# A change to a kernel

A Trainium2 kernel in raw Bass. Each change is traced through the code before it is run; then its result is given, and at the end why.

## The inputs

From the reference program:

~~~python
kernel_name = 'mk_audio_tower_d1_tok_audfeat512_r4_f575de'
~~~

The reference program's inputs, by name, type and shape:

~~~text
x: float32 [64, 256, 128]
L0_tok_W: float32 [128, 640]
L0_tok_b: float32 [128]
L0_tok_gamma: float32 [128]
L0_tok_beta: float32 [128]
L0_attn_pos_emb: float32 [1, 511, 128]
L0_attn_Wq: float32 [128, 128]
L0_attn_bq: float32 [128]
L0_attn_Wk: float32 [128, 128]
L0_attn_bk: float32 [128]
L0_attn_Wv: float32 [128, 128]
L0_attn_bv: float32 [128]
L0_attn_Wp: float32 [128, 128]
L0_attn_bp: float32 [128]
L0_attn_Wo: float32 [128, 128]
L0_attn_bo: float32 [128]
L0_attn_pos_bias_u: float32 [8, 16]
L0_attn_pos_bias_v: float32 [8, 16]
L0_ffn_Wa: float32 [3, 160, 160]
L0_ffn_ba: float32 [3, 160]
L0_ffn_Ws: float32 [3, 160, 160]
L0_ffn_bs: float32 [3, 160]
~~~

## The kernel

This version passes the check below. Parts that the changes do not touch are left out, as marked.

~~~python
import concourse.bass as bass
from concourse import mybir
from concourse.alu_op_type import AluOpType as ALU
from contextlib import ExitStack
F32 = mybir.dt.float32
BF16 = mybir.dt.bfloat16
ACT = mybir.ActivationFunctionType
AX_X = mybir.AxisListType.X
PARTS = 128
QUERY_PART = (0, 0, 1, 1, 0, 2)
KEY_PART = (0, 1, 0, 1, 2, 0)
SLOTS = len(QUERY_PART)
EPS = 1e-5
def wait(engine, semaphore, value):
    if not (isinstance(value, int) and value <= 0):
        engine.wait_ge(semaphore, value)
def dram(ap, offset, pattern):
    return bass.AP(tensor=ap.tensor, offset=offset, ap=pattern)
class Shapes:
    def __init__(self, x, conv_w, pos_emb, pos_bias_u):
        self.B, self.S, self.D = x.shape
        self.CONTEXT = conv_w.shape[1] // self.D
        self.T = self.S - self.CONTEXT + 1
        self.P = pos_emb.shape[1]
        self.H, self.DK = pos_bias_u.shape
        self.TT = self.T // 2
        self.QT = self.T // 4
        self.J0 = PARTS
        self.J1 = self.T - PARTS
        self.PAIRS = self.B // 2
        self.ROW = self.B * self.T
        self.VW = self.DK + 1
        self.PW = 512
        assert self.D == PARTS and self.H * self.DK == self.D and self.T == 252 and self.B == 64
def build(nc, x, tok_w, tok_b, tok_gamma, tok_beta, pos_emb, wq, bq, wk, bk, wv, bv, wp, bp, wo, bo, bias_u, bias_v,
          out):
    s = Shapes(x, tok_w, pos_emb, bias_u)
    scratch = {
        "q": nc.dram_tensor("scratch_q", [SLOTS * PARTS, s.ROW], BF16, kind="Internal").ap(),
        "k": nc.dram_tensor("scratch_k", [SLOTS * PARTS, s.ROW], BF16, kind="Internal").ap(),
        "p": nc.dram_tensor("scratch_p", [SLOTS * PARTS, s.PW], BF16, kind="Internal").ap(),
        "c": nc.dram_tensor("scratch_c", [3, s.H * s.PW], BF16, kind="Internal").ap(),
        "v": nc.dram_tensor("scratch_v", [s.H * PARTS, s.B * 2 * s.VW], F32, kind="Internal").ap(),
        "h": nc.dram_tensor("scratch_h", [2 * s.TT, s.B * s.D], F32, kind="Internal").ap(),
        "o": nc.dram_tensor("scratch_o", [s.H * 2 * s.B // 16 * PARTS, 4 * s.TT], F32, kind="Internal").ap(),
    }
    with ExitStack() as ctx:
        ident = ctx.enter_context(nc.sbuf_tensor("ident", [PARTS, PARTS], F32))
        ones = ctx.enter_context(nc.sbuf_tensor("ones", [PARTS, PARTS], F32))
        eps = ctx.enter_context(nc.sbuf_tensor("eps", [PARTS, 1], F32))
        zeros = ctx.enter_context(nc.sbuf_tensor("zeros", [PARTS, 1], F32))
        with ExitStack() as early:
            y = early.enter_context(nc.sbuf_tensor("y", [PARTS, s.ROW], F32))
            norm = early.enter_context(nc.sbuf_tensor("norm", [PARTS, 8], F32))
            conv_block(nc, s, x, tok_w, tok_b, tok_gamma, tok_beta, ident, ones, eps, zeros, y, norm)
            project_block(nc, s, pos_emb, wq, bq, wk, bk, wv, bv, wp, bp, bias_u, bias_v, ident, ones, eps, zeros, y, norm,
                          scratch)
        attend_block(nc, s, ident, scratch)
        finish_block(nc, s, wo, bo, ident, ones, eps, zeros, scratch, out)
def opener(nc, ctx):
    def sb(name, shape, dt=F32):
        return ctx.enter_context(nc.sbuf_tensor(name, shape, dt))
    def ps(name, shape=(PARTS, 512), dt=F32):
        return ctx.enter_context(nc.psum_tensor(name, list(shape), dt))
    def sem(name):
        return ctx.enter_context(nc.semaphore(name))
    return sb, ps, sem
def conv_block(nc, s, x, tok_w, tok_b, tok_gamma, tok_beta, ident, ones, eps, zeros, y, norm):
    U = 4
    STEPS = s.PAIRS // U
    NT = 2 * s.T
    with ExitStack() as ctx:
        sb, ps, sem = opener(nc, ctx)
# ... lines 74 to 83 left out
        const_set = sem("const_set")
# ... lines 85 to 100 left out
        def _(sp):
            sp.dma_start(w_in[:, :], tok_w).then_inc(w_loaded, 16)
            for i, v in enumerate((tok_b, tok_gamma, tok_beta)):
                sp.dma_start(vec[:, i:i + 1], v.rearrange("(p a) -> p a", a=1)).then_inc(vec_loaded, 16)
            def step(k):
                for u in range(U):
                    n = U * k + u
                    wait(sp, x_transposed, n - U + 1)
                    sp.dma_start(x_in[:, u, :].rearrange("p (a c) -> p a c", a=4),
                                 dram(x, 2 * s.S * s.D * n, [[s.D, PARTS], [PARTS * s.D, 4], [1, s.D]]))\
                      .then_inc(x_loaded[u], 16)
            step(0)
            with sp.Fori(1, STEPS) as k:
                step(k)
        @block.gpsimd
        def _(pool):
            nc.gpsimd.memset(ident[:, :], 0.0).then_inc(const_set, 1)
            nc.gpsimd.memset(ones[:, :], 1.0).then_inc(const_set, 1)
            nc.gpsimd.memset(eps[:, :], EPS).then_inc(const_set, 1)
            nc.gpsimd.memset(zeros[:, :], 0.0).then_inc(const_set, 1)
            pool.wait_ge(const_set, 4)
            nc.gpsimd.affine_select(out=ident[:, :], in_=ident[:, :], compare_op=ALU.not_equal, fill=1.0, base=0,
                                    pattern=[[-1, PARTS]], channel_multiplier=1).then_inc(ident_ready, 1)
# ... lines 124 to 150 left out
            def step(k):
                for u in range(U):
                    transpose_x(u, k)
                    if not (isinstance(k, int) and k == 0 and u == 0):
                        convolve((u - 1) % U, U * k + u - 1)
# ... lines 156 to 161 left out
        def _(act):
            act.wait_ge(w_transposed, 2)
            nc.scalar.activation(w_t[:, 0:4, :].rearrange("p a c -> p (a c)"), w_p[0][:, :], ACT.Copy)\
              .then_inc(w_copied, 1)
            nc.scalar.activation(w_t[:, 4, :], w_p[1][:, 0:PARTS], ACT.Copy).then_inc(w_copied, 1)
            act.wait_ge(vec_loaded, 48)
            def copy_x(u, n):
                act.wait_ge(x_transposed, n + 1)
                wait(act, y_ready, n - 1)
                nc.scalar.activation(x_t[:, u % 2, :], x_tp[u % 2][:, :], ACT.Copy).then_inc(x_copied, 1)
            def copy_y(u, n):
                act.wait_ge(y_ready, n + 1)
                nc.scalar.activation(y[:, bass.ds(NT * n, NT)], y_p[u % 2][:, 0:NT], ACT.Identity,
                                     bias=vec[:, 0:1]).then_inc(y_copied, 1)
            def step(k):
                for u in range(U):
                    copy_x(u, U * k + u)
                    if not (isinstance(k, int) and k == 0 and u == 0):
                        copy_y((u - 1) % U, U * k + u - 1)
            step(0)
            with act.Fori(1, STEPS) as k:
                step(k)
            copy_y(U - 1, s.PAIRS - 1)
            act.wait_ge(moments_ready, 1)
            act.wait_ge(const_set, 4)
            nc.scalar.activation(mv[:, 2:3], mv[:, 1:2], ACT.Sqrt, bias=eps[:, 0:1]).then_inc(std_ready, 1)
        @block.vector
        def _(dve):
            with dve.Fori(0, s.PAIRS) as n:
                dve.wait_ge(y_copied, n + 1)
                nc.vector.bn_stats(stats[:, bass.ds(n, 1), :].rearrange("p a b -> p (a b)"),
                                   y[:, bass.ds(NT * n, NT)]).then_inc(stats_done, 1)
            dve.wait_ge(stats_done, s.PAIRS)
            nc.vector.bn_aggr(mv[:, 0:2], stats[:, :, :].rearrange("p a b -> p (a b)")).then_inc(moments_ready, 1)
            dve.wait_ge(std_ready, 1)
            nc.vector.reciprocal(mv[:, 4:5], mv[:, 2:3]).then_inc(norm_step, 1)
            dve.wait_ge(norm_step, 1)
            dve.wait_ge(vec_loaded, 48)
            nc.vector.tensor_tensor(norm[:, 0:1], mv[:, 4:5], vec[:, 1:2], ALU.mult).then_inc(norm_step, 1)
            dve.wait_ge(norm_step, 2)
            nc.vector.tensor_tensor(mv[:, 3:4], mv[:, 0:1], norm[:, 0:1], ALU.mult).then_inc(norm_step, 1)
            dve.wait_ge(norm_step, 3)
            nc.vector.tensor_tensor(norm[:, 1:2], vec[:, 2:3], mv[:, 3:4], ALU.subtract)
def project_block(nc, s, pos_emb, wq, bq, wk, bk, wv, bv, wp, bp, bias_u, bias_v, ident, ones, eps, zeros, y, norm, scratch):
    U = 4
    STEPS = s.PAIRS // U
    NT = 2 * s.T
    GB = 4
    SCALE = float(s.DK) ** -0.5
    with ExitStack() as ctx:
        sb, ps, sem = opener(nc, ctx)
# ... lines 213 to 245 left out
        pos_loaded = sem("pos_loaded")
# ... lines 247 to 277 left out
        STORES = 2 * SLOTS + 1
        block = ctx.enter_context(nc.Block())
        @block.sync
        def _(sp):
            for i, w in enumerate((wq, wk, wv, wp)):
                sp.dma_start(w_qkvp[:, i, :], w).then_inc(w_loaded, 16)
            for i, v in enumerate((bq, bk, bp)):
                sp.dma_start(vec[:, i:i + 1], v.rearrange("(p a) -> p a", a=1)).then_inc(w_loaded, 16)
            for i, v in enumerate((bias_u, bias_v)):
                sp.dma_start(vec[:, 3 + i:4 + i], dram(v, 0, [[1, PARTS], [1, 1]])).then_inc(w_loaded, 16)
            sp.dma_start(bv_row[0:1, :].rearrange("p (a c) -> p a c", a=4), dram(bv, 0, [[s.D, 1], [0, 4], [1, s.D]]))\
              .then_inc(w_loaded, 16)
            for a in range(4):
                rows = min(PARTS, s.P - PARTS * a)
                sp.dma_start(pos_in[0:rows, a, :], pos_emb[0, PARTS * a:PARTS * a + rows, :]).then_inc(pos_loaded, 16)
            sp.wait_ge(bias_cut, 1)
            for part in range(3):
                sp.dma_start(bv_stack[part:part + 1, :], bv_parts[0:1, part, :]).then_inc(bias_stacked, 16)
            sp.wait_ge(pos_cut, 2)
            for slot in range(SLOTS):
                sp.dma_start(dram(scratch["p"], s.PW * slot, [[s.PW * SLOTS, PARTS], [1, s.PW]]),
                             pos_parts[:, KEY_PART[slot], :]).then_inc(tables_stored, 16)
            for part in range(3):
                sp.dma_start(dram(scratch["c"], s.H * s.PW * part, [[s.PW, s.H], [1, s.PW]]),
                             c_parts[:, part, :]).then_inc(tables_stored, 16)
            def store_h(u, k):
                n = U * k + u
                sp.wait_ge(h_copied, n + 1)
                sp.dma_start(dram(scratch["h"], 2 * s.D * n,
                                  [[s.B * s.D, s.TT], [s.TT * s.B * s.D, 2], [1, 2 * s.D]]),
                             h_sb[:, u, :, :].rearrange("p (a b) c -> p a (b c)", a=2)).then_inc(h_stored[u], 16)
            def store_group(i, k):
                n = U * k + 2 * i + 1
                b0 = GB * (2 * k + i)
                sp.wait_ge(q_step, 4 * (n + 1))
                for slot in range(SLOTS):
                    sp.dma_start(dram(scratch["q"], b0 * s.TT + s.ROW * slot,
                                      [[s.ROW * SLOTS, PARTS], [s.B * s.TT, 2], [1, GB * s.TT]]),
                                 q_parts[:, i, QUERY_PART[slot], :, :]).then_inc(qkv_stored[i], 16)
                sp.wait_ge(k_step, 3 * (n + 1))
                for slot in range(SLOTS):
                    sp.dma_start(dram(scratch["k"], b0 * s.T + s.ROW * slot,
                                      [[s.ROW * SLOTS, PARTS], [1, GB * s.T]]),
                                 k_parts[:, i, KEY_PART[slot], :]).then_inc(qkv_stored[i], 16)
                sp.wait_ge(v_copied, 2 * (n + 1))
                sp.dma_start(dram(scratch["v"], b0 * 2 * s.VW,
                                  [[s.B * 2 * s.VW, PARTS], [PARTS * s.B * 2 * s.VW, s.H], [1, GB * 2 * s.VW]]),
                             v_sb[:, i, :, :, :, :].rearrange("p h b j c -> p h (b j c)")).then_inc(qkv_stored[i], 16)
            def step(k):
                for u in range(U):
                    store_h(u, k)
                    if u % 2 and not (isinstance(k, int) and k == 0):
                        store_group(u // 2, k - 1)
            step(0)
            with sp.Fori(1, STEPS) as k:
                step(k)
            for i in range(2):
                store_group(i, STEPS - 1)
            sp.wait_ge(tables_stored, 16 * (SLOTS + 3))
            for u in range(U):
                sp.wait_ge(h_stored[u], 16 * STEPS)
            for i in range(2):
                sp.wait_ge(qkv_stored[i], 16 * STORES * STEPS)
        @block.gpsimd
        def _(pool):
            nc.gpsimd.memset(head_mask[:, :], 1.0).then_inc(pool_set, 1)
            pool.wait_ge(pool_set, 1)
            nc.gpsimd.affine_select(out=head_mask[:, :], in_=head_mask[:, :], compare_op=ALU.is_ge, fill=0.0, base=0,
                                    pattern=[[-s.DK, s.H]], channel_multiplier=1).then_inc(pool_set, 1)
            pool.wait_ge(pool_set, 2)
            nc.gpsimd.affine_select(out=head_mask[:, :], in_=head_mask[:, :], compare_op=ALU.is_ge, fill=0.0,
                                    base=s.DK - 1, pattern=[[s.DK, s.H]], channel_multiplier=-1)\
              .then_inc(pool_set, 1)
            nc.gpsimd.memset(v_sb[:, :, :, :, :, :], 0.0).then_inc(pool_set, 1)
            pool.wait_ge(pool_set, 4)
            nc.gpsimd.memset(v_sb[:, :, :, :, :, s.DK:s.VW], 1.0).then_inc(pool_set, 1)
            pool.wait_ge(pool_set, 5)
            def cut_keys(u, k):
                n = U * k + u
                pool.wait_ge(k_biased, n + 1)
                left, zero = k_f[:, u % 2, :], zeros[:, :].to_broadcast([PARTS, NT])
                part = [k_parts[:, u // 2, j, NT * (u % 2):NT * (u % 2 + 1)] for j in range(3)]
                nc.gpsimd.tensor_tensor(left, left, part[0], ALU.subtract).then_inc(k_step, 1)
                pool.wait_ge(k_step, 3 * n + 1)
                nc.gpsimd.tensor_tensor(part[1], left, zero, ALU.add).then_inc(k_step, 1)
                pool.wait_ge(k_step, 3 * n + 2)
                nc.gpsimd.tensor_tensor(part[2], left, part[1], ALU.subtract).then_inc(k_step, 1)
            for u in range(U):
                cut_keys(u, 0)
            with pool.Fori(1, STEPS) as k:
                for u in range(U):
                    cut_keys(u, k)
        @block.tensor
        def _(pe):
            pe.wait_ge(pos_loaded, 64)
            for a in range(4):
                rows = min(PARTS, s.P - PARTS * a)
# ... lines 375 to 423 left out
            def step(k):
                for u in range(U):
                    n = U * k + u
                    turn_h(u, n)
                    if not (isinstance(k, int) and n < 2):
                        turn_xn((u - 2) % U, n - 2)
                    if not (isinstance(k, int) and n < 3):
                        project((u - 3) % U, n - 3)
# ... lines 432 to 440 left out
        def _(act):
# ... lines 442 to 466 left out
            def copy_qkv(u, k):
# ... lines 468 to 485 left out
                for j, keys in enumerate((s.J0, s.J1)):
                    nc.scalar.activation(dst[0:keys, :, :, j, :], src[0:keys, j, :, :, :], ACT.Copy)\
                      .then_inc(v_copied, 1)
            def step(k, last=False):
                for u in range(U):
                    n = U * k + u
                    if not (last and u == U - 1):
                        make_h((u + 1) % U, n + 1)
                    copy_h(u, k)
                    if not (isinstance(k, int) and n < 1):
                        deviation((u - 1) % U, n - 1)
                    if not (isinstance(k, int) and n < 2):
                        copy_xn((u - 2) % U, n - 2)
                    if not (isinstance(k, int) and n < 3):
                        copy_qkv((u - 3) % U, k if u >= 3 else k - 1)
# ... lines 501 to 515 left out
        def _(dve):
            dve.wait_ge(w_loaded, 160)
            nc.vector.tensor_scalar(vec[:, 5:6], vec[:, 0:1], vec[:, 3:4], SCALE, ALU.add, ALU.mult).then_inc(setup, 1)
            nc.vector.tensor_scalar(vec[:, 6:7], vec[:, 4:5], vec[:, 3:4], SCALE, ALU.subtract, ALU.mult)\
              .then_inc(setup, 1)
            nc.vector.memset(pos_f[:, s.P:s.PW], 0.0).then_inc(setup, 1)
            dve.wait_ge(setup, 3)
            dve.wait_ge(pool_set, 3)
            nc.vector.tensor_scalar(vu_block[:, :], head_mask[:, :], vec[:, 6:7], None, ALU.mult).then_inc(vu_ready, 1)
            nc.vector.memset(c_f[:, s.P:s.PW], 0.0).then_inc(setup, 1)
            dve.wait_ge(c_ready, 1)
            nc.vector.tensor_copy(c_f[:, 0:s.P], k_p[0:s.H, 0:s.P]).then_inc(setup, 1)
# ... lines 528 to 531 left out
            for full, left, part, cut in ((bv_row, bv_row, bv_parts, bias_cut), (c_f, c_f, c_parts, pos_cut),
                                          (pos_f, pos_r, pos_parts, pos_cut)):
                nc.vector.tensor_copy(part[:, 0, :], full[:, :]).then_inc(setup, 1)
                dve.wait_ge(setup, done + 1)
                nc.vector.tensor_tensor(left[:, :], full[:, :], part[:, 0, :], ALU.subtract).then_inc(setup, 1)
                dve.wait_ge(setup, done + 2)
                nc.vector.tensor_copy(part[:, 1, :], left[:, :]).then_inc(setup, 1)
                dve.wait_ge(setup, done + 3)
                nc.vector.tensor_tensor(part[:, 2, :], left[:, :], part[:, 1, :], ALU.subtract).then_inc(cut, 1)
                done += 3
            def stats_of(u, n):
# ... lines 543 to 546 left out
            def invert(u, n):
                dve.wait_ge(std_ready, n + 1)
                nc.vector.reciprocal(rstd[:, u, :], std[:, u, :]).then_inc(rstd_ready, 1)
# ... lines 550 to 560 left out
            def cut_queries(u, k):
# ... lines 562 to 566 left out
                part = [q_parts[:, u // 2, j, :, :].rearrange("p a (b t) -> p b a t", b=GB)
                        [:, 2 * (u % 2):2 * (u % 2) + 2, :, :] for j in range(3)]
                nc.vector.tensor_copy(part[0], left).then_inc(q_step, 1)
                dve.wait_ge(q_step, 4 * n + 1)
                nc.vector.tensor_tensor(left, left, part[0], ALU.subtract).then_inc(q_step, 1)
                dve.wait_ge(q_step, 4 * n + 2)
                nc.vector.tensor_copy(part[1], left).then_inc(q_step, 1)
                dve.wait_ge(q_step, 4 * n + 3)
                nc.vector.tensor_tensor(part[2], left, part[1], ALU.subtract).then_inc(q_step, 1)
            def step(k):
                for u in range(U):
                    n = U * k + u
                    stats_of(u, n)
                    dve.wait_ge(stats_done, n + 1)
                    if isinstance(k, int) and n < 1:
                        moments(u)
                    else:
                        invert((u - 1) % U, n - 1)
                        moments(u)
                        normalise((u - 1) % U, n - 1)
                    if not (isinstance(k, int) and n < 4):
                        cut_queries(u, k - 1)
            step(0)
            step(1)
            with dve.Fori(2, STEPS) as k:
                step(k)
            invert(U - 1, s.PAIRS - 1)
# ... lines 594 to 596 left out
def attend_block(nc, s, ident, scratch):
    UNITS = 2 * s.H
    ITERS = 4
    G = UNITS * ITERS
    IB = s.B // ITERS
    NP = IB // 2
    HALF = IB // 2
    CT = 7
    CHUNKS = s.QT // CT
    CN = CT * s.B
    UROW = s.B * s.T
    STACK = SLOTS * s.DK
    CROWS = STACK + 3
    EW = 256
    AHEAD = ITERS + 1
    BESIDE = (((ITERS, 4),), ((ITERS, 5),), ((ITERS, 6),), ((ITERS, 7), (ITERS, 8)),
              ((AHEAD, 0),), ((AHEAD, 1),), ((AHEAD, 2),), ((AHEAD, 3),))
    assert CHUNKS == 9 and NP == len(BESIDE)
    with ExitStack() as ctx:
        sb, ps, sem = opener(nc, ctx)
        pos = sb("pos", [CROWS, 2 * s.PW], BF16)
        q_all = sb("q_all", [CROWS, 2 * s.B * s.TT], BF16)
        bd_t = sb("bd_t", [PARTS, 2 * UROW])
        bd_in = sb("bd_in", [PARTS, 2, HALF, 2, s.TT])
        q_in = sb("q_in", [STACK, 2, HALF, s.TT], BF16)
        k_in = sb("k_in", [STACK, 2, HALF, s.T], BF16)
        v_in = sb("v_in", [PARTS, 2, HALF, 2, s.VW])
        neg_max = sb("neg_max", [s.TT, 4, 2])
        e_sb = sb("e_sb", [s.TT, 2, 2, EW])
        e_t = sb("e_t", [PARTS, 4, 2 * s.T])
        o_sb = sb("o_sb", [PARTS, IB // 4, s.TT])
        bd_p = [ps(f"bd_p{i}") for i in range(3)]
        s_p = [ps(f"s_p{i}") for i in range(2)]
        e_p = [ps(f"e_p{i}") for i in range(2)]
        o_p = ps("o_p")
        const_set = sem("const_set3")
        pos_loaded = sem("pos_loaded3")
        q_all_loaded = sem("q_all_loaded")
        bd_ready = sem("bd_ready")
        bd_copied = sem("bd_copied")
        in_loaded = [sem(f"in_loaded{i}") for i in range(2)]
        v_loaded = [sem(f"v_loaded{i}") for i in range(2)]
        s_ready = sem("s_ready")
        max_ready = sem("max_ready")
        exp_done = sem("exp_done")
        e_turned = sem("e_turned")
        e_copied = sem("e_copied")
        o_ready = sem("o_ready")
        o_cleared = sem("o_cleared")
        o_copied = sem("o_copied")
# ... lines 647 to 649 left out
        def _(sp):
            def load_half(g, half):
                unit, head = g // ITERS, g // (2 * ITERS)
                b0 = (g % ITERS) * IB + half * HALF
                wait(sp, s_ready, NP * (g - 1) + NP // 2 * (half + 1))
                sp.wait_ge(bd_copied, CHUNKS * ITERS * (unit + 1))
                sp.dma_start(bd_in[:, half, :, :, :].rearrange("p b j t -> p (b j t)"),
                             bd_t[:, bass.ds((unit % 2) * UROW + b0 * s.T, HALF * s.T)]).then_inc(in_loaded[half], 16)
                sp.dma_start(q_in[:, half, :, :].rearrange("p b t -> p (b t)"),
                             dram(scratch["q"], head * STACK * s.ROW + (unit % 2) * s.B * s.TT + b0 * s.TT,
                                  [[s.ROW, STACK], [1, HALF * s.TT]]))\
                  .then_inc(in_loaded[half], 16)
                sp.dma_start(k_in[:, half, :, :].rearrange("p b t -> p (b t)"),
                             dram(scratch["k"], head * STACK * s.ROW + b0 * s.T, [[s.ROW, STACK], [1, HALF * s.T]]))\
                  .then_inc(in_loaded[half], 16)
            def load_values(g, half):
                head = g // (2 * ITERS)
                b0 = (g % ITERS) * IB + half * HALF
                wait(sp, o_ready, NP // 2 * (g - 1) + NP // 4 * (half + 1))
                sp.dma_start(v_in[:, half, :, :, :].rearrange("p b j c -> p (b j c)"),
                             dram(scratch["v"], head * PARTS * s.B * 2 * s.VW + b0 * 2 * s.VW,
                                  [[s.B * 2 * s.VW, PARTS], [1, HALF * 2 * s.VW]])).then_inc(v_loaded[half], 16)
            def store_o(g):
                sp.wait_ge(o_copied, g + 1)
                row = IB // 4 * s.TT
                sp.dma_start(dram(scratch["o"], g * PARTS * row, [[row, PARTS], [1, row]]),
                             o_sb[:, :, :].rearrange("p m t -> p (m t)")).then_inc(o_stored, 16)
            load_half(0, 0)
            load_values(0, 0)
            load_half(0, 1)
            load_values(0, 1)
            def step(g, first=False):
                if not first:
                    store_o(g - 1)
                load_half(g + 1, 0)
                load_values(g + 1, 0)
                load_half(g + 1, 1)
                load_values(g + 1, 1)
            step(0, first=True)
            with sp.Fori(1, G - 1) as g:
                step(g)
            store_o(G - 2)
            store_o(G - 1)
            sp.wait_ge(o_stored, 16 * G)
        @block.gpsimd
        def _(pool):
            nc.gpsimd.memset(q_all[STACK:CROWS, :], 1.0).then_inc(const_set, 1)
            pool.wait_ge(const_set, 1)
            nc.gpsimd.memset(e_sb[:, :, :, s.T:EW], 0.0).then_inc(const_set, 1)
            PCOLS = s.PW // 8
            def load_positions(head, part, cols, before):
                wait(pool, pos_loaded, 16 * before)
                at = (head % 2) * s.PW + part * cols
                pool.dma_start(pos[0:STACK, bass.ds(at, cols)],
                             dram(scratch["p"], head * STACK * s.PW + part * cols, [[s.PW, STACK], [1, cols]]))\
                  .then_inc(pos_loaded, 16)
                pool.dma_start(pos[STACK:CROWS, bass.ds(at, cols)],
                             dram(scratch["c"], head * s.PW + part * cols, [[s.H * s.PW, 3], [1, cols]]))\
                  .then_inc(pos_loaded, 16)
            PART = s.B // ITERS * s.TT
            def load_queries(unit, part, before):
                wait(pool, q_all_loaded, 16 * before)
                pool.dma_start(q_all[0:STACK, bass.ds((unit % 2) * s.B * s.TT + part * PART, PART)],
                             dram(scratch["q"],
                                  (unit // 2) * STACK * s.ROW + (unit % 2) * s.B * s.TT + part * PART,
                                  [[s.ROW, STACK], [1, PART]])).then_inc(q_all_loaded, 16)
            def load_next_queries(i):
                wait(pool, bd_ready, CHUNKS * ITERS * (i // ITERS))
                load_queries(i // ITERS + 1, i % ITERS, i + ITERS)
            def load_next_positions(i):
                wait(pool, bd_ready, CHUNKS * 2 * ITERS * (i // 8))
                load_positions(i // 8 + 1, i % 8, PCOLS, 2 * (i + 1))
            load_positions(0, 0, s.PW, 0)
            for i in range(ITERS):
                load_queries(0, i, i)
            LAST_P, LAST_Q = G - 2 * ITERS, G - ITERS
            for i in range(2 * ITERS):
                load_next_queries(i)
                load_next_positions(i)
            with pool.Fori(2 * ITERS, LAST_P) as i:
                load_next_queries(i)
                load_next_positions(i)
            with pool.Fori(LAST_P, LAST_Q) as i:
                load_next_queries(i)
        @block.tensor
        def _(pe):
            pe.wait_ge(const_set, 2)
            pe.wait_ge(o_cleared, 1)
            def position_chunk(i, c):
                head, quarter, tile = i // 8, (i // 2) % 4, i % 2
                if c == 0:
                    pe.wait_ge(q_all_loaded, 16 * ITERS * (i // ITERS + 1))
                    pe.wait_ge(pos_loaded, 32 * (8 * (i // 8) + 1))
                wait(pe, bd_copied, CHUNKS * i + c - 2)
                window = pe.snap((head % 2) * s.PW + PARTS * tile + s.T - 1 - s.QT * quarter - CT * c - (CT - 1))
                column = pe.snap(((i // ITERS) % 2) * s.B * s.TT + ((i // 2) % 2) * s.QT + CT * c)
                for t in range(CT):
                    last = nc.tensor.matmul(
                        bd_p[c % 3][:, s.B * t:s.B * (t + 1)],
                        pos[:, bass.ds(window + (CT - 1 - t), PARTS)],
                        bass.AP(tensor=q_all[:, :].tensor, offset=column + t,
                                ap=[[2 * s.B * s.TT, CROWS], [s.TT, s.B]]),
                        start=True, stop=True)
                last.then_inc(bd_ready, 1)
            def scores(g, p):
                half = p // (NP // 2)
                if p % (NP // 2) == 0:
                    pe.wait_ge(in_loaded[half], 48 * (g + 1))
                wait(pe, exp_done, 2 * (NP * g + p - 1))
                for i in range(2):
                    b = (2 * p + i) % HALF
                    bank, c = s_p[p % 2], s.T * i
                    nc.tensor.matmul(bank[0:s.TT, c:c + s.J0], bd_in[:, half, b, 0, :], ident[:, :], start=(i == 0),
                                     stop=False, is_transpose=True, skip_group_check=True)
                    nc.tensor.matmul(bank[0:s.TT, c + s.J0:c + s.T], bd_in[0:s.J1, half, b, 1, :],
                                     ident[0:s.J1, 0:s.J1], start=False, stop=False, is_transpose=True,
                                     skip_group_check=True)
                    last = nc.tensor.matmul(bank[0:s.TT, c:c + s.T], q_in[:, half, b, :], k_in[:, half, b, :],
                                            start=False, stop=True, skip_group_check=True)
                last.then_inc(s_ready, 1)
            def turn_weights(n, p):
                pe.wait_ge(exp_done, 2 * (n + 1))
                wait(pe, e_copied, n - 1)
                for i in range(2):
                    for j in range(2):
                        c = s.T * i + s.TT * j
                        last = nc.tensor.matmul(e_p[p % 2][:, c:c + s.TT], e_sb[:, p % 2, i, PARTS * j:PARTS * (j + 1)],
                                                ident[0:s.TT, 0:s.TT], start=True, stop=True, is_transpose=True)
                last.then_inc(e_turned, 1)
            def values(n, g, p):
                half = p // (NP // 2)
                if p % (NP // 2) == 0:
                    pe.wait_ge(v_loaded[half], 16 * (g + 1))
                if p == 0:
                    wait(pe, o_copied, g)
                pe.wait_ge(e_copied, n + 2)
                for j in range(2):
                    for i in range(4):
                        c = s.T * (i % 2) + s.TT * j
                        last = nc.tensor.matmul(
                            o_p[32 * i:32 * i + s.VW, s.TT * (p // 2):s.TT * (p // 2 + 1)],
                            v_in[:, half, (2 * p + i) % HALF, j, :], e_t[:, (p + i // 2) % 4, c:c + s.TT],
                            start=(j == 0), stop=(j == 1))
                last.then_inc(o_ready, 1)
            def step(g, more, first=False):
                for p in range(NP):
                    scores(g, p)
                    for ahead, c in BESIDE[p]:
                        if ahead <= more:
                            position_chunk(g + ahead, c)
                    if not (first and p < 1):
                        turn_weights(NP * g + p - 1, (p - 1) % NP)
                    if p % 2 and not (first and p < 3):
                        values(NP * g + p - 3, g if p >= 3 else g - 1, (p - 3) % NP)
            for c in range(CHUNKS):
                position_chunk(0, c)
            with pe.Fori(1, ITERS) as i:
                for c in range(CHUNKS):
                    position_chunk(i, c)
            for c in range(4):
                position_chunk(ITERS, c)
            step(0, AHEAD, first=True)
            with pe.Fori(1, G - AHEAD) as g:
                step(g, AHEAD)
            step(G - AHEAD, ITERS)
            with pe.Fori(G - ITERS, G) as g:
                step(g, 0)
            turn_weights(NP * G - 1, NP - 1)
            values(NP * G - 2, G - 1, NP - 2)
        @block.scalar
        def _(act):
            def copy_chunk(i, c, g=-1):
                unit, part, tile = i // 4, (i // 2) % 2, i % 2
                if c == 0:
                    for half in range(2):
                        wait(act, in_loaded[half], 48 * (g + 1))
                act.wait_ge(bd_ready, CHUNKS * i + c + 1)
                first = act.snap((unit % 2) * UROW + tile * s.TT + part * s.QT + CT * c)
                dst = bass.AP(tensor=bd_t[:, :].tensor, offset=first,
                              ap=[[2 * UROW, PARTS], [1, CT], [s.T, s.B]])
                nc.scalar.activation(dst, bd_p[c % 3][:, 0:CN].rearrange("p (t b) -> p t b", t=CT), ACT.Copy)\
                  .then_inc(bd_copied, 1)
            def exps(n, p):
                act.wait_ge(max_ready, n + 1)
                wait(act, e_turned, n - 1)
                for i in range(2):
                    nc.scalar.activation(e_sb[:, p % 2, i, 0:s.T], s_p[p % 2][0:s.TT, s.T * i:s.T * (i + 1)], ACT.Exp,
                                         bias=neg_max[:, p % 4, i:i + 1]).then_inc(exp_done, 1)
            def step(g, more):
                for p in range(NP):
                    for ahead, c in BESIDE[p]:
                        if ahead <= more:
                            copy_chunk(g + ahead, c, g)
                    exps(NP * g + p, p)
            for i in range(ITERS):
                for c in range(CHUNKS):
                    copy_chunk(i, c)
            for c in range(4):
                copy_chunk(ITERS, c)
            step(0, AHEAD)
            with act.Fori(1, G - AHEAD) as g:
                step(g, AHEAD)
            step(G - AHEAD, ITERS)
            with act.Fori(G - ITERS, G) as g:
                step(g, 0)
        @block.vector
        def _(dve):
            def maxima(n, p):
                dve.wait_ge(s_ready, n + 1)
                nc.vector.tensor_reduce(neg_max[:, p % 4, :],
                                        s_p[p % 2][0:s.TT, 0:2 * s.T].rearrange("p (b t) -> p b t", b=2), AX_X,
                                        ALU.max, negate=True).then_inc(max_ready, 1)
            def copy_weights(n, g, p):
                dve.wait_ge(e_turned, n + 1)
                if not (isinstance(n, int) and n < 4):
                    dve.wait_ge(o_ready, (NP // 2) * g + p // 2 - 1)
                nc.vector.tensor_copy(e_t[:, p % 4, :], e_p[p % 2][:, 0:2 * s.T]).then_inc(e_copied, 1)
            def copy_o(g):
                dve.wait_ge(o_ready, NP // 2 * (g + 1))
                wait(dve, o_stored, 16 * g)
                nc.vector.tensor_copy(o_sb[:, :, :].rearrange("p m t -> p (m t)"), o_p[:, 0:s.TT * IB // 4])\
                  .then_inc(o_copied, 1)
            def step(g, first=False):
                for p in range(NP):
                    maxima(NP * g + p, p)
                    if not (first and p < 1):
                        copy_weights(NP * g + p - 1, g if p else g - 1, (p - 1) % NP)
                    if p == 2 and not first:
                        copy_o(g - 1)
            nc.vector.memset(o_p[:, :], 0.0).then_inc(o_cleared, 1)
            step(0, first=True)
            step(1)
            with dve.Fori(2, G) as g:
                step(g)
            copy_weights(NP * G - 1, G - 1, NP - 1)
            copy_o(G - 1)
def finish_block(nc, s, wo, bo, ident, ones, eps, zeros, scratch, out):
    U = 4
    QUARTERS = 4
    STEPS = 2 * QUARTERS
    N = STEPS * U
    TILES = 4
    NT = TILES * s.TT
    with ExitStack() as ctx:
        sb, ps, sem = opener(nc, ctx)
        wo_sb = sb("wo_sb", [PARTS, s.D])
# ... lines 896 to 939 left out
        def _(sp):
# ... lines 941 to 946 left out
            sp.dma_start(bo_row[0:1, :].rearrange("p (a c) -> p a c", a=TILES),
                         dram(bo, 0, [[s.D, 1], [0, TILES], [1, s.D]])).then_inc(w_loaded, 16)
            sp.dma_start(wo_sb[:, :], wo).then_inc(w_loaded, 16)
            def load(k, u):
                n = U * k + u
                wait(sp, o_normed, n - U + 1)
                sp.dma_start(o_in[:, u, :],
                             dram(scratch["o"], k * iteration + 32 * u * row,
                                  [[STEPS * iteration, s.H], [row, s.DK], [1, row]])).then_inc(o_loaded[u], 16)
                wait(sp, r_ready, n - U + 1)
                sp.dma_start(h_in[:, u, :].rearrange("p (m c) -> p m c", m=TILES),
# ... lines 958 to 968 left out
            for part in range(3):
                sp.dma_start(bo_stack[part:part + 1, :], bo_parts[0:1, part, :]).then_inc(bias_stacked, 16)
            load(0, 2)
            load(0, 3)
# ... lines 973 to 984 left out
        @block.gpsimd
        def _(pool):
            def add(k, u):
                n = U * k + u
                pool.wait_ge(z_ready, n + 1)
                wait(pool, out_stored[u], 16 * k)
                nc.gpsimd.tensor_tensor(out_sb[:, u, :, :], r_sb[:, u, :, :], z_sb[:, u, :, :], ALU.add)\
                  .then_inc(out_ready, 1)
            for u in range(U):
                add(0, u)
            with pool.Fori(1, STEPS) as k:
                for u in range(U):
                    add(k, u)
        @block.tensor
        def _(pe):
            pe.wait_ge(w_loaded, 32)
            pe.wait_ge(bias_stacked, 48)
            pe.wait_ge(setup, 1)
            pe.wait_ge(spread_ready, 1)
            pe.wait_ge(inverse_placed, 32)
            def spread_inverse(k, u):
                wait(pe, o_normed, U * k + u - U + 1)
                nc.tensor.matmul(inverse_p[u][:, 0:NT], spread[:, :], inverse[:, k, NT * u:NT * u + NT],
                                 start=True, stop=True).then_inc(inverse_ready, 1)
            def project(k, u):
                n = U * k + u
                pe.wait_ge(o_normed, n + 1)
                wait(pe, r_ready, n - U + 1)
                bank = a_p[u]
                nc.tensor.matmul(bank[0:s.TT, :], ones_bf[:, 0:s.TT], bo_stack[:, :], start=True, stop=False,
                                 skip_group_check=True)
                for m in range(TILES):
                    last = nc.tensor.matmul(bank[0:s.TT, s.D * m:s.D * m + s.D], o_n[:, u, s.TT * m:s.TT * m + s.TT],
                                            wo_sb[:, :], start=False, stop=True, skip_group_check=True)
                last.then_inc(attention_ready, 1)
            def step(k, last=False):
                for u in range(U):
                    if not (last and u >= U - 2):
                        spread_inverse(k if u < 2 else k + 1, (u + 2) % U)
                    project(k, u)
            spread_inverse(0, 0)
            spread_inverse(0, 1)
            step(0)
            with pe.Fori(1, STEPS - 1) as k:
                step(k)
            step(STEPS - 1, last=True)
        @block.scalar
        def _(act):
            def deviation(n, u):
                act.wait_ge(moments_ready, n + 1)
                nc.scalar.activation(std[:, u, :], mv[:, u, :, 1], ACT.Sqrt, bias=eps[0:s.TT, 0:1])\
                  .then_inc(std_ready, 1)
            def normed(n, u):
                act.wait_ge(coefficients_ready, n + 1)
                wait(act, out_ready, n - 1)
                for b in range(TILES):
                    last = nc.scalar.activation(z_sb[:, u, b, :], r_sb[:, u, b, :], ACT.Identity,
                                                bias=shift[:, u, b:b + 1], scale=scale[:, u, b:b + 1])
                last.then_inc(z_ready, 1)
            def step(k):
                for u in range(U):
                    n = U * k + u
                    deviation(n, u)
                    if not (isinstance(k, int) and u < 2):
                        normed(n - 2, (u - 2) % U)
            step(0)
            with act.Fori(1, STEPS) as k:
                step(k)
            normed(N - 2, U - 2)
            normed(N - 1, U - 1)
        @block.vector
        def _(dve):
# ... lines 1057 to 1093 left out
            def invert(n, u):
                dve.wait_ge(std_ready, n + 1)
                nc.vector.reciprocal(scale[:, u, :], std[:, u, :]).then_inc(scale_ready, 1)
            def shift_of(n, u):
                dve.wait_ge(scale_ready, n + 1)
                nc.vector.scalar_tensor_tensor(shift[:, u, :], mv[:, u, :, 0], -1.0, scale[:, u, :], ALU.mult,
                                               ALU.mult).then_inc(coefficients_ready, 1)
            def step(k, last=False):
                for u in range(U):
                    n = U * k + u
                    if not (last and u == U - 1):
                        divide(k if u < U - 1 else k + 1, (u + 1) % U)
                    residual(k, u)
                    dve.wait_ge(stats_done, n + 1)
                    if isinstance(k, int) and n < 1:
                        moments(u)
                    else:
                        invert(n - 1, (u - 1) % U)
                        moments(u)
                        shift_of(n - 1, (u - 1) % U)
# ... lines 1114 to 1120 left out
_INS = ["x", "L0_tok_W", "L0_tok_b", "L0_tok_gamma", "L0_tok_beta", "L0_attn_pos_emb", "L0_attn_Wq", "L0_attn_bq",
        "L0_attn_Wk", "L0_attn_bk", "L0_attn_Wv", "L0_attn_bv", "L0_attn_Wp", "L0_attn_bp", "L0_attn_Wo",
        "L0_attn_bo", "L0_attn_pos_bias_u", "L0_attn_pos_bias_v"]
def kernel(**inputs):
# ... lines 1125 to 1130 left out
    for name in _INS:
        a = _np.ascontiguousarray(inputs[name])
        arrays[f"in_{name}"] = a
        args.append(nc.dram_tensor(f"in_{name}", a.shape, _mybir.dt.from_np(a.dtype), kind="ExternalInput").ap())
    batches, steps, channels = inputs["x"].shape
    frames = steps - inputs["L0_tok_W"].shape[1] // channels + 1
    out = nc.dram_tensor("out_0", (batches, frames, channels), _mybir.dt.float32, kind="ExternalOutput").ap()
# ... lines 1138 to 1141 left out
~~~

## The check

Each version is built for the chip and then run in the instruction-level simulator with its race detector on. The run must end, and the outputs must be finite and agree with the reference within bounds. A version can fail by a data race, a semaphore race, a deadlock, NaN or inf, wrong values, a read of memory that it has not written, or a refusal by the build. The simulator fills memory that was never written with NaN and refuses most reads of bytes that still belong to an earlier tile. The race detector takes semaphore waits and drains, with what follows from them, as order. Queue order serves between TensorE's matmuls and transposes, except in the row-tile case below; on another engine it does not order a compute instruction's write after an earlier compute instruction's read, whatever the distance. It also counts as data races, when nothing orders them, two engines on one PSUM bank and 32-partition quadrant, reads included; two matmuls from different row tiles of one tiling mode into one bank and quadrant; and two Pool instructions in which different Q7 cores both read or both write the same 16 partitions, the cores being counted from each operand's start partition. A wait on an engine's compute instruction covers its earlier compute instructions. Most reads of SBUF or PSUM bytes last written under another tensor's name are refused, padding included.

## Change 1, to the kernel above

~~~diff
--- before.py
+++ after.py
@@ -31,6 +31,7 @@
         self.ROW = self.B * self.T
         self.VW = self.DK + 1
         self.PW = 512
+        self.PROWS = SLOTS * self.DK + 3
         assert self.D == PARTS and self.H * self.DK == self.D and self.T == 252 and self.B == 64
 def build(nc, x, tok_w, tok_b, tok_gamma, tok_beta, pos_emb, wq, bq, wk, bk, wv, bv, wp, bp, wo, bo, bias_u, bias_v,
           out):
@@ -38,8 +39,7 @@
     scratch = {
         "q": nc.dram_tensor("scratch_q", [SLOTS * PARTS, s.ROW], BF16, kind="Internal").ap(),
         "k": nc.dram_tensor("scratch_k", [SLOTS * PARTS, s.ROW], BF16, kind="Internal").ap(),
-        "p": nc.dram_tensor("scratch_p", [SLOTS * PARTS, s.PW], BF16, kind="Internal").ap(),
-        "c": nc.dram_tensor("scratch_c", [3, s.H * s.PW], BF16, kind="Internal").ap(),
+        "p": nc.dram_tensor("scratch_p", [s.H * s.PROWS, s.PW], BF16, kind="Internal").ap(),
         "v": nc.dram_tensor("scratch_v", [s.H * PARTS, s.B * 2 * s.VW], F32, kind="Internal").ap(),
         "h": nc.dram_tensor("scratch_h", [2 * s.TT, s.B * s.D], F32, kind="Internal").ap(),
         "o": nc.dram_tensor("scratch_o", [s.H * 2 * s.B // 16 * PARTS, 4 * s.TT], F32, kind="Internal").ap(),
@@ -295,10 +295,11 @@
                 sp.dma_start(bv_stack[part:part + 1, :], bv_parts[0:1, part, :]).then_inc(bias_stacked, 16)
             sp.wait_ge(pos_cut, 2)
             for slot in range(SLOTS):
-                sp.dma_start(dram(scratch["p"], s.PW * slot, [[s.PW * SLOTS, PARTS], [1, s.PW]]),
+                sp.dma_start(dram(scratch["p"], s.PW * slot,
+                                  [[s.PW * s.PROWS, s.H], [s.PW * SLOTS, s.DK], [1, s.PW]]),
                              pos_parts[:, KEY_PART[slot], :]).then_inc(tables_stored, 16)
             for part in range(3):
-                sp.dma_start(dram(scratch["c"], s.H * s.PW * part, [[s.PW, s.H], [1, s.PW]]),
+                sp.dma_start(dram(scratch["p"], s.PW * (SLOTS * s.DK + part), [[s.PW * s.PROWS, s.H], [1, s.PW]]),
                              c_parts[:, part, :]).then_inc(tables_stored, 16)
             def store_h(u, k):
                 n = U * k + u
@@ -606,7 +607,10 @@
     CN = CT * s.B
     UROW = s.B * s.T
     STACK = SLOTS * s.DK
-    CROWS = STACK + 3
+    CROWS = s.PROWS
+    CYCLE = 2 * ITERS
+    WINDOWS = 4
+    WW = s.QT - 1 + PARTS
     EW = 256
     AHEAD = ITERS + 1
     BESIDE = (((ITERS, 4),), ((ITERS, 5),), ((ITERS, 6),), ((ITERS, 7), (ITERS, 8)),
@@ -614,8 +618,8 @@
     assert CHUNKS == 9 and NP == len(BESIDE)
     with ExitStack() as ctx:
         sb, ps, sem = opener(nc, ctx)
-        pos = sb("pos", [CROWS, 2 * s.PW], BF16)
-        q_all = sb("q_all", [CROWS, 2 * s.B * s.TT], BF16)
+        pos = sb("pos", [CROWS, WINDOWS, WW], BF16)
+        q_all = sb("q_all", [CROWS, 2, s.B, s.TT], BF16)
         bd_t = sb("bd_t", [PARTS, 2 * UROW])
         bd_in = sb("bd_in", [PARTS, 2, HALF, 2, s.TT])
         q_in = sb("q_in", [STACK, 2, HALF, s.TT], BF16)
@@ -630,7 +634,9 @@
         e_p = [ps(f"e_p{i}") for i in range(2)]
         o_p = ps("o_p")
         const_set = sem("const_set3")
+        ones_set = sem("ones_set")
         pos_loaded = sem("pos_loaded3")
+        first_queries_loaded = sem("first_queries_loaded")
         q_all_loaded = sem("q_all_loaded")
         bd_ready = sem("bd_ready")
         bd_copied = sem("bd_copied")
@@ -674,6 +680,11 @@
                 row = IB // 4 * s.TT
                 sp.dma_start(dram(scratch["o"], g * PARTS * row, [[row, PARTS], [1, row]]),
                              o_sb[:, :, :].rearrange("p m t -> p (m t)")).then_inc(o_stored, 16)
+            for part in range(ITERS):
+                first, count = part * s.B // ITERS, s.B // ITERS
+                sp.dma_start(q_all[0:STACK, 0, first:first + count, :].rearrange("p b t -> p (b t)"),
+                             dram(scratch["q"], first * s.TT, [[s.ROW, STACK], [1, count * s.TT]]))\
+                  .then_inc(first_queries_loaded, 16)
             load_half(0, 0)
             load_values(0, 0)
             load_half(0, 1)
@@ -693,63 +704,49 @@
             sp.wait_ge(o_stored, 16 * G)
         @block.gpsimd
         def _(pool):
-            nc.gpsimd.memset(q_all[STACK:CROWS, :], 1.0).then_inc(const_set, 1)
-            pool.wait_ge(const_set, 1)
-            nc.gpsimd.memset(e_sb[:, :, :, s.T:EW], 0.0).then_inc(const_set, 1)
-            PCOLS = s.PW // 8
-            def load_positions(head, part, cols, before):
-                wait(pool, pos_loaded, 16 * before)
-                at = (head % 2) * s.PW + part * cols
-                pool.dma_start(pos[0:STACK, bass.ds(at, cols)],
-                             dram(scratch["p"], head * STACK * s.PW + part * cols, [[s.PW, STACK], [1, cols]]))\
+            PART = s.B // ITERS
+            def load_positions(i):
+                wait(pool, pos_loaded, 16 * i)
+                wait(pool, bd_ready, CHUNKS * (i - WINDOWS + 1))
+                head, quarter, tile = i // CYCLE, (i // 2) % 4, i % 2
+                first = PARTS * tile + s.T - s.QT - s.QT * quarter
+                pool.dma_start(pos[:, bass.ds(i % WINDOWS, 1), :].rearrange("p a c -> p (a c)"),
+                               dram(scratch["p"], head * CROWS * s.PW + first, [[s.PW, CROWS], [1, WW]]))\
                   .then_inc(pos_loaded, 16)
-                pool.dma_start(pos[STACK:CROWS, bass.ds(at, cols)],
-                             dram(scratch["c"], head * s.PW + part * cols, [[s.H * s.PW, 3], [1, cols]]))\
-                  .then_inc(pos_loaded, 16)
-            PART = s.B // ITERS * s.TT
-            def load_queries(unit, part, before):
-                wait(pool, q_all_loaded, 16 * before)
-                pool.dma_start(q_all[0:STACK, bass.ds((unit % 2) * s.B * s.TT + part * PART, PART)],
-                             dram(scratch["q"],
-                                  (unit // 2) * STACK * s.ROW + (unit % 2) * s.B * s.TT + part * PART,
-                                  [[s.ROW, STACK], [1, PART]])).then_inc(q_all_loaded, 16)
-            def load_next_queries(i):
+            def load_queries(i):
+                wait(pool, q_all_loaded, 16 * i)
                 wait(pool, bd_ready, CHUNKS * ITERS * (i // ITERS))
-                load_queries(i // ITERS + 1, i % ITERS, i + ITERS)
-            def load_next_positions(i):
-                wait(pool, bd_ready, CHUNKS * 2 * ITERS * (i // 8))
-                load_positions(i // 8 + 1, i % 8, PCOLS, 2 * (i + 1))
-            load_positions(0, 0, s.PW, 0)
+                unit, part = i // ITERS + 1, i % ITERS
+                pool.dma_start(q_all[0:STACK, bass.ds(unit % 2, 1), bass.ds(part * PART, PART), :]
+                               .rearrange("p a b t -> p (a b t)"),
+                               dram(scratch["q"],
+                                    (unit // 2) * STACK * s.ROW + ((unit % 2) * s.B + part * PART) * s.TT,
+                                    [[s.ROW, STACK], [1, PART * s.TT]])).then_inc(q_all_loaded, 16)
+            for i in range(WINDOWS):
+                load_positions(i)
+            nc.gpsimd.memset(q_all[STACK:CROWS, 1, :, :], 1.0).then_inc(const_set, 1)
             for i in range(ITERS):
-                load_queries(0, i, i)
-            LAST_P, LAST_Q = G - 2 * ITERS, G - ITERS
-            for i in range(2 * ITERS):
-                load_next_queries(i)
-                load_next_positions(i)
-            with pool.Fori(2 * ITERS, LAST_P) as i:
-                load_next_queries(i)
-                load_next_positions(i)
-            with pool.Fori(LAST_P, LAST_Q) as i:
-                load_next_queries(i)
+                load_queries(i)
+                load_positions(i + WINDOWS)
+            with pool.Fori(ITERS, G - ITERS) as i:
+                load_queries(i)
+                load_positions(i + WINDOWS)
         @block.tensor
         def _(pe):
-            pe.wait_ge(const_set, 2)
+            pe.wait_ge(ones_set, 1)
             pe.wait_ge(o_cleared, 1)
-            def position_chunk(i, c):
-                head, quarter, tile = i // 8, (i // 2) % 4, i % 2
+            def position_chunk(i, j, c):
                 if c == 0:
-                    pe.wait_ge(q_all_loaded, 16 * ITERS * (i // ITERS + 1))
-                    pe.wait_ge(pos_loaded, 32 * (8 * (i // 8) + 1))
+                    wait(pe, q_all_loaded, 16 * (i - j % ITERS))
+                    pe.wait_ge(pos_loaded, 16 * (i + 1))
                 wait(pe, bd_copied, CHUNKS * i + c - 2)
-                window = pe.snap((head % 2) * s.PW + PARTS * tile + s.T - 1 - s.QT * quarter - CT * c - (CT - 1))
-                column = pe.snap(((i // ITERS) % 2) * s.B * s.TT + ((i // 2) % 2) * s.QT + CT * c)
+                unit, part = j // ITERS, (j // 2) % 2
                 for t in range(CT):
-                    last = nc.tensor.matmul(
-                        bd_p[c % 3][:, s.B * t:s.B * (t + 1)],
-                        pos[:, bass.ds(window + (CT - 1 - t), PARTS)],
-                        bass.AP(tensor=q_all[:, :].tensor, offset=column + t,
-                                ap=[[2 * s.B * s.TT, CROWS], [s.TT, s.B]]),
-                        start=True, stop=True)
+                    query = CT * c + t
+                    window = s.QT - 1 - query
+                    last = nc.tensor.matmul(bd_p[c % 3][:, s.B * t:s.B * (t + 1)],
+                                            pos[:, j % WINDOWS, window:window + PARTS],
+                                            q_all[:, unit, :, part * s.QT + query], start=True, stop=True)
                 last.then_inc(bd_ready, 1)
             def scores(g, p):
                 half = p // (NP // 2)
@@ -791,29 +788,32 @@
                             v_in[:, half, (2 * p + i) % HALF, j, :], e_t[:, (p + i // 2) % 4, c:c + s.TT],
                             start=(j == 0), stop=(j == 1))
                 last.then_inc(o_ready, 1)
-            def step(g, more, first=False):
+            def step(g, j, more, first=False):
                 for p in range(NP):
                     scores(g, p)
                     for ahead, c in BESIDE[p]:
                         if ahead <= more:
-                            position_chunk(g + ahead, c)
+                            position_chunk(g + ahead, (j + ahead) % CYCLE, c)
                     if not (first and p < 1):
                         turn_weights(NP * g + p - 1, (p - 1) % NP)
                     if p % 2 and not (first and p < 3):
                         values(NP * g + p - 3, g if p >= 3 else g - 1, (p - 3) % NP)
-            for c in range(CHUNKS):
-                position_chunk(0, c)
-            with pe.Fori(1, ITERS) as i:
+            pe.wait_ge(first_queries_loaded, 16 * ITERS)
+            for i in range(ITERS):
                 for c in range(CHUNKS):
-                    position_chunk(i, c)
+                    position_chunk(i, i, c)
+            pe.wait_ge(const_set, 2)
             for c in range(4):
-                position_chunk(ITERS, c)
-            step(0, AHEAD, first=True)
-            with pe.Fori(1, G - AHEAD) as g:
-                step(g, AHEAD)
-            step(G - AHEAD, ITERS)
+                position_chunk(ITERS, ITERS, c)
+            step(0, 0, AHEAD, first=True)
+            HEADS = (G - 1 - AHEAD) // CYCLE
+            with pe.Fori(0, HEADS) as head:
+                for j in range(CYCLE):
+                    step(head * CYCLE + 1 + j, (1 + j) % CYCLE, AHEAD)
+            for g in range(HEADS * CYCLE + 1, G - ITERS):
+                step(g, g % CYCLE, min(AHEAD, G - 1 - g))
             with pe.Fori(G - ITERS, G) as g:
-                step(g, 0)
+                step(g, 0, 0)
             turn_weights(NP * G - 1, NP - 1)
             values(NP * G - 2, G - 1, NP - 2)
         @block.scalar
@@ -876,6 +876,8 @@
                         copy_weights(NP * g + p - 1, g if p else g - 1, (p - 1) % NP)
                     if p == 2 and not first:
                         copy_o(g - 1)
+            nc.vector.memset(q_all[STACK:CROWS, 0, :, :], 1.0).then_inc(ones_set, 1)
+            nc.vector.memset(e_sb[:, :, :, s.T:EW], 0.0).then_inc(const_set, 1)
             nc.vector.memset(o_p[:, :], 0.0).then_inc(o_cleared, 1)
             step(0, first=True)
             step(1)
~~~

### Trace

1. The hunks in order:
 - `Shapes` gains `PROWS = SLOTS * DK + 3`.
 - `scratch["p"]` becomes `[H * PROWS, PW]`; `scratch["c"]` goes.
 - The `tables_stored` DMAs of project_block write both tables into `scratch["p"]`.
 - attend_block constants: `CROWS`, `CYCLE`, `WINDOWS`, `WW`.
 - `pos` becomes `[CROWS, 4, WW]`; `q_all` becomes `[CROWS, 2, B, TT]`.
 - New semaphores `ones_set` and `first_queries_loaded`.
 - SP loads unit 0 of `q_all`.
 - Pool: `load_positions(i)` per window slot, `load_queries(i)`, and a memset of the slot 1 ones rows.
 - PE: new waits, `position_chunk(i, j, c)` with static operand addresses, step loop unrolled by eight.
 - DVE: memsets of the slot 0 ones rows and of the `e_sb` padding.

2. Numbers. `STACK + 3` rows must fit 128 partitions and 32-row output strips must hold `VW`. With DK = 16 and H = 8: STACK 96, CROWS 99, VW 17. T 252, TT 126, QT 63, G 64, WW = 62 + 128 = 190.

3. Table layout. Slots: `[[s.PW * s.PROWS, s.H], [s.PW * SLOTS, s.DK], [1, s.PW]]` at offset PW*slot puts partition h*16+d in row 99h + 6d + slot, at most 99h + 95. Constants go to row 99h + 96 + part. The last is 99*7 + 98 = 791 of 792 rows. The rows are disjoint, and all 512 columns of all 792 rows are written. Within a head the row order is still 6d + slot, matching `scratch["q"]` rows. The source is `[128, 512]` against an 8 x 16 x 512 pattern; finish_block's `o_in[:, u, :]` load already pairs a 128-partition SBUF side with such a DRAM pattern, and partitions stay in dim 0 on the SBUF side, as the Trainium skill's DMA page demands. `sp.wait_ge(tables_stored, 16 * (SLOTS + 3))` = 144 still counts nine DMAs.

4. Window arithmetic. Old column start: 128*tile + 251 - 63*quarter - (7c + t). New: the slot begins at `PARTS * tile + s.T - s.QT - s.QT * quarter` = 128*tile + 189 - 63*quarter, plus `s.QT - 1 - query` = 62 - query. The sum is identical. Slot start ranges from 0 (quarter 3, tile 0) to 317 (quarter 0, tile 1); 317 + 190 = 507 <= 512. Inside the slot the window runs from 0 (query 62) to 62 (query 0), ending at 190. Columns from P up to 512 come from the zeroed `pos_f` and `c_f` tails. No bound is crossed.

5. Query operand. Old offset: (unit%2)*64*126 + part*63 + 7c + t, stride 126, 64 values. `q_all[:, unit, :, part * s.QT + query]` gives the same address; j//4 with j = i mod 8 is unit%2, and (j//2)%2 is the part. Window slot `j % WINDOWS` equals i%4, the slot the Pool DMA uses. Both operands are bf16 with 99 partitions from partition 0.

6. Can a window be overwritten while read? `load_positions(i)` writes slot i%4, last read by iteration i-4. Its final increment makes `bd_ready` 9(i-3), and the wait is `CHUNKS * (i - WINDOWS + 1)` = 9(i-3). i = 4 waits 9, i = 30 waits 243, i = 63 waits 540. The increment is on the last matmul of the chunk, and the Trainium skill's TensorE page says matmuls complete in program order. Only one DMA is in flight on `pos_loaded`, because of `wait(pool, pos_loaded, 16 * i)`, so PE's `16 * (i + 1)` can be met only once DMA i has landed.

7. Queries. `load_queries(i)` fills part i%4 of unit i//4 + 1. i = 0..3 fills slot 1 with no earlier reader. i = 4 writes slot 0 for unit 2 after `bd_ready` 36, which is all of unit 0. i = 59 writes unit 15 after 504, all of unit 13. PE waits `16 * (i - j % ITERS)`: i = 4 waits 64, i = 35 (j = 3) waits 512, i = 60 (j = 4) waits 960. The Pool issues 60 such DMAs, 960 in total, each serialised. For unit 0 the value is 0 and skipped, and `pe.wait_ge(first_queries_loaded, 16 * ITERS)` = 64 stands instead; four concurrent SP DMAs share that semaphore, but the only wait is for their total, which no partial mix reaches. The overwrite of slot 0 is ordered after the SP DMAs through PE's wait and `bd_ready`.

8. Ones rows. Slot 0 rows 96..98: DVE memset, `ones_set` 1, PE waits it at the start. Slot 1 rows: Pool memset adds 1 to `const_set`, DVE's `e_sb` memset adds the other, and `pe.wait_ge(const_set, 2)` precedes `position_chunk(ITERS, ITERS, c)`, the first read of slot 1. It also precedes `turn_weights`, the first read of `e_sb` padding. Two engines increment `const_set`, but 2 needs both. The DMAs touch rows 0..95 only, and ACT writes `e_sb` columns 0..251 while the memset has 252..255. Start partition 96 and the SBUF targets suit both engines.

9. Does Pool order now deadlock? After four window loads, the sequence is queries(0), positions(4) waiting 9, queries(1), positions(5) waiting 18, queries(2), positions(6) waiting 27, queries(3), positions(7) waiting 36. From Pool, PE's iterations 0..3 need only windows 0..3; beside them they need the SP query load, `ones_set`, `o_cleared` and ACT's copies of the chunks. Iteration 4 needs queries(3), which sits behind a wait for 27. At iteration 8 PE needs `q_all_loaded` 128, that is queries(7), behind positions(10) waiting 63, i.e. iterations 0..6. Iteration i needs positions(i), waiting through i-4. Every need looks strictly backward. ACT drains the prologue chunks as before, and SP's q_all loads precede `load_half(0, 0)`, whose `bd_copied` 36 wait would otherwise block them.

10. PE loop coverage. HEADS = 58//8 = 7, so the loop runs g = 1..56 with j = (1 + j)%8 = g%8. The static tail is 57, 58 (more 5) and 59 (more 4); then 60..63 with more 0. The old schedule was 1..58 with 5, 59 with 4, 60..63 with 0. The same `bd_ready` order follows, so ACT's `copy_chunk` order, its banks c%3 and the wait 9i + c - 2 still match. In the last loop j = 0 is harmless because no `ahead` is <= 0.

11. Can the dynamic views be flattened? `pos[:, bass.ds(i % WINDOWS, 1), :]` resembles the `stats` view in conv_block. `q_all[0:STACK, bass.ds(unit % 2, 1), bass.ds(part * PART, PART), :]` merges a size-1 dim with a 16 x 126 run that is itself contiguous; the bytes are one run of 2016 elements, equal to the DRAM side. The size-1 dim's step is never taken, so the view is well-defined, although no printed line merges exactly such a pair.

12. SBUF lifetime. `pos` shrinks from 2048 to 1520 bytes and `q_all` keeps 32256. SP and DVE now write `q_all` at block entry; project_block's SP waits all its stores before its block ends, and attend_block's earlier first writes (Pool into `q_all`) rested on the same block boundary. No printed line reads `scratch["c"]` any more. Parts of finish_block are left out, and none of its printed lines names it.

13. Weighing. Addresses, counts and last trips agree. The riskiest new access is the rolling rewrite of `pos` slots, closed by `wait(pool, bd_ready, CHUNKS * (i - WINDOWS + 1))`. Residual doubt lies in builder handling of the merged size-1 view and of the longer PE loop's register expressions. The forecast is a pass.

Verdict before the run: it passes the check (chance of passing: 87 in 100).

### Result

The version passed the check.

## Why change 1 passed

A near version failed with a data race:

~~~text
RaceCondition: Serialization hazard (Pool instruction with Q7 core 6 writing SBUF partitions 96-111 then Pool instruction with Q7 core 0 writing SBUF partitions 96-111): the earlier instruction is Pool instruction #117 and engine Pool is only synchronized with Pool instructions through #112 when the current instruction issues; two Q7 cores both reading, or both writing, the same 16 SBUF partitions at the same time can corrupt data and hang the Pool engine (seen on trn2 hardware). Make the Pool engine wait for the earlier instruction's completion before it issues the current one.
Earlier instruction:
[cut]
~~~

From that version to this one:

~~~diff
--- before.py
+++ after.py
@@ -637,4 +637,5 @@
         ones_set = sem("ones_set")
         pos_loaded = sem("pos_loaded3")
+        first_queries_loaded = sem("first_queries_loaded")
         q_all_loaded = sem("q_all_loaded")
         bd_ready = sem("bd_ready")
@@ -684,5 +685,5 @@
                 sp.dma_start(q_all[0:STACK, 0, first:first + count, :].rearrange("p b t -> p (b t)"),
                              dram(scratch["q"], first * s.TT, [[s.ROW, STACK], [1, count * s.TT]]))\
-                  .then_inc(q_all_loaded, 16)
+                  .then_inc(first_queries_loaded, 16)
             load_half(0, 0)
             load_values(0, 0)
@@ -714,5 +715,5 @@
                   .then_inc(pos_loaded, 16)
             def load_queries(i):
-                wait(pool, q_all_loaded, 16 * (i + ITERS))
+                wait(pool, q_all_loaded, 16 * i)
                 wait(pool, bd_ready, CHUNKS * ITERS * (i // ITERS))
                 unit, part = i // ITERS + 1, i % ITERS
@@ -724,5 +725,4 @@
             for i in range(WINDOWS):
                 load_positions(i)
-            nc.gpsimd.memset(e_sb[:, :, :, s.T:EW], 0.0).then_inc(const_set, 1)
             nc.gpsimd.memset(q_all[STACK:CROWS, 1, :, :], 1.0).then_inc(const_set, 1)
             for i in range(ITERS):
@@ -738,5 +738,5 @@
             def position_chunk(i, j, c):
                 if c == 0:
-                    pe.wait_ge(q_all_loaded, 16 * (i - j % ITERS + ITERS))
+                    wait(pe, q_all_loaded, 16 * (i - j % ITERS))
                     pe.wait_ge(pos_loaded, 16 * (i + 1))
                 wait(pe, bd_copied, CHUNKS * i + c - 2)
@@ -799,4 +799,5 @@
                     if p % 2 and not (first and p < 3):
                         values(NP * g + p - 3, g if p >= 3 else g - 1, (p - 3) % NP)
+            pe.wait_ge(first_queries_loaded, 16 * ITERS)
             for i in range(ITERS):
                 for c in range(CHUNKS):
@@ -877,4 +878,5 @@
                         copy_o(g - 1)
             nc.vector.memset(q_all[STACK:CROWS, 0, :, :], 1.0).then_inc(ones_set, 1)
+            nc.vector.memset(e_sb[:, :, :, s.T:EW], 0.0).then_inc(const_set, 1)
             nc.vector.memset(o_p[:, :], 0.0).then_inc(o_cleared, 1)
             step(0, first=True)
~~~

The easiest place to break was the Pool engine's pair of setup memsets. The kernel before the change writes `q_all[STACK:CROWS, :]`, then has `pool.wait_ge(const_set, 1)`, then writes the `e_sb` padding. Change 1 removes that wait.

The near version kept both memsets on Pool with nothing between them: `e_sb[:, :, :, s.T:EW]` first, then `q_all[STACK:CROWS, 1, :, :]`. With STACK 96, the `e_sb` operand starts at partition 0 and spans 126 rows, so core 6 writes partitions 96-111. The `q_all` operand starts at 96, and cores are counted from there, so core 0 writes its three rows in the same group. The message names exactly this: core 6 then core 0, both writing 96-111, with no wait on the earlier instruction.

The deciding rule comes from the check's statement and the message. The Trainium skill's GPSIMD page adds that consecutive Pool instructions are no barrier between cores.

In the passing version `nc.vector.memset(e_sb[:, :, :, s.T:EW], 0.0)` does the padding on the Vector engine. Pool has one compute instruction left in attend_block, so the pair no longer exists. PE still gets both results through `pe.wait_ge(const_set, 2)`.

On a chip. No chip run of this version is shown, and a pass in the simulator leaves that open.

The trace in hindsight. The forecast was right. Steps 4 to 10 carry it: the recounted window starts (0 to 317), the waits (243 and 540 on `bd_ready`, 512 and 960 on `q_all_loaded`) and the loop coverage (7 trips of eight steps for g = 1 to 56, then 57 to 59, then 60 to 63) all hold. 

The gap is in step 8. It checked readiness for PE and said start partition 96 suits both engines, but never mapped Q7 cores from the start partition or noted the removed `pool.wait_ge(const_set, 1)`. The real hazard was therefore not closed, only absent. Step 11's doubt about flattening the size-1 view and step 13's about register expressions are settled for the build and simulator. Step 12 left parts of finish_block unseen.

To carry over. When a change reorders Pool memsets or drops a wait between them, map each operand's 16-partition groups to Q7 cores from its own start partition, and look for different cores writing one group with no completion wait between.
